# A change to a kernel

A Trainium2 kernel in raw Bass. Each change is traced through the code before it is run; then its result is given, and at the end why.

## The inputs

From the reference program:

~~~python
kernel_name = 'mk_sandwich_d1_jaxref_r8_809da3'
~~~

The reference program's inputs, by name, type and shape:

~~~text
L0_attn_x: float32 [16, 512, 128]
L0_attn_Wq: float32 [128, 128]
L0_attn_bq: float32 [128]
L0_attn_Wk: float32 [128, 128]
L0_attn_bk: float32 [128]
L0_attn_Wv: float32 [128, 128]
L0_ffn_wqkv: float32 [2, 128, 1536]
L0_ffn_q_scale: float32 [2, 64]
L0_ffn_k_scale: float32 [2, 64]
L0_ffn_wo: float32 [2, 512, 128]
L0_ffn_ln_g: float32 [2, 128]
L0_ffn_ln_b: float32 [2, 128]
L0_ffn_w1: float32 [2, 128, 682]
L0_ffn_b1: float32 [2, 682]
L0_ffn_w2: float32 [2, 341, 128]
L0_ffn_b2: float32 [2, 128]
~~~

## The kernel

This version passes the check below. Parts that the changes do not touch are left out, as marked.

~~~python
from contextlib import ExitStack
from itertools import count
import numpy as np
import concourse.bass as bass
from concourse import mybir
F32 = mybir.dt.float32
BF16 = mybir.dt.bfloat16
F32R = mybir.dt.float32r
I32 = mybir.dt.int32
ALU = mybir.AluOpType
ACT = mybir.ActivationFunctionType
AXX = mybir.AxisListType.X
P = 128
SEQS, SEQ, DIM = 16, 512, 128
TILES = SEQ // P
NT = SEQS * TILES
DEPTH, HEADS, DH, WIN = 2, 8, 64, 64
INNER = HEADS * DH
PAIRS = HEADS // 2
HID = DIM * 4 * 2 // 3
CH = 3
HC = (HID + CH) // CH
HL = HID - (CH - 1) * HC
GAMMA = 0.96875
EPS = 1e-5
MASKED = -1e30
RSQRT_SEED = float(0x5F3759DF)
NEWTON = 3
NEWTON_STEPS = 3 + 3 * NEWTON
E_GROUP = 4
WAITS = 16
def shape_constants():
    p = np.arange(P)
    ident = np.eye(P, dtype=np.float32)
    shift = np.zeros((P, 5, P), np.float32)
# ... lines 36 to 42 left out
    decay = np.where(e >= 0, np.power(np.float32(GAMMA), np.maximum(e, 0)), 0).astype(np.float32)
    half = np.arange(0, DH, 2, dtype=np.float32)
# ... lines 45 to 49 left out
    scale = np.power(base[None, :], power[:, None]).astype(np.float32)
    scale = np.concatenate([scale, scale], axis=-1)
    cos, sin = np.cos(freqs), np.sin(freqs)
    sign = np.where(np.arange(DH) < DH // 2, -1.0, 1.0).astype(np.float32)
    rot = np.stack([8.0 * cos * scale, 8.0 * sin * sign * scale, cos / scale, sin * sign / scale])
    rot = rot.reshape(4, TILES, P, DH).transpose(2, 1, 0, 3)
# ... lines 56 to 58 left out
    ok[:, :, :WIN] = k >= q
    ok[:, :, WIN:] = k <= q
    ok[0, :WIN, :WIN] = False
    mask = np.where(ok, 0.0, MASKED).astype(np.float32)
# ... lines 63 to 68 stand in the diff
class Tile:
    def __init__(self, layer, batch, j):
        self.layer, self.batch, self.slot = layer, batch + j // TILES, j % TILES
        self.n = self.batch * TILES + self.slot
    def back(self, k):
        return Tile(self.layer, self.batch, self.slot - k)
    def there(self):
        return not isinstance(self.n, int) or 0 <= self.n < NT
    def at(self, n):
# ... lines 78 to 83 stand in the diff
    with eng.Fori(1, SEQS - 1) as b:
        for j in range(1, TILES + 1):
            body(Tile(layer, b, j))
# ... lines 87 to 99 left out
class Newton:
    def __init__(self, dve, nc, sem, base, v, half, y, tmp):
        self.dve, self.nc, self.sem, self.base = dve, nc, sem, base
        self.v, self.half, self.y, self.tmp = v, half, y, tmp
    def seed(self):
        v = self.nc.vector
        v.tensor_scalar(self.half, self.v, -0.5, None, ALU.mult).then_inc(self.sem, 1)
        v.tensor_scalar(self.tmp.bitcast(I32), self.v.bitcast(I32), 1, None, ALU.logical_shift_right).then_inc(self.sem, 1)
    def guess(self):
        self.dve.wait_ge(self.sem, self.base + 2)
        self.nc.vector.tensor_scalar(self.y.bitcast(I32), self.tmp.bitcast(I32), -1.0, RSQRT_SEED,
                                     ALU.mult, ALU.add).then_inc(self.sem, 1)
    def square(self, k):
        self.dve.wait_ge(self.sem, self.base + 3 + 3 * k)
        self.nc.vector.tensor_tensor(self.tmp, self.y, self.y, ALU.mult).then_inc(self.sem, 1)
    def times_v(self, k):
        self.dve.wait_ge(self.sem, self.base + 4 + 3 * k)
        self.nc.vector.tensor_tensor(self.tmp, self.tmp, self.half, ALU.mult).then_inc(self.sem, 1)
    def update(self, k):
        self.dve.wait_ge(self.sem, self.base + 5 + 3 * k)
        self.nc.vector.scalar_tensor_tensor(out=self.y, in0=self.tmp, scalar=1.5, in1=self.y,
                                            op0=ALU.add, op1=ALU.mult).then_inc(self.sem, 1)
    def whole(self):
        self.seed()
        self.guess()
        for k in range(NEWTON):
# ... lines 126 to 132 stand in the diff
        def sem(name):
            return ctx.enter_context(nc.semaphore(name))
        x1 = sb("x1", [P, NT, DIM])
# ... lines 136 to 141 stand in the diff
        mask_b = sb("mask_b", [P, 8 * P], BF16)
        wq_s, wk_s, wv_s = sb("wq_s", [P, P]), sb("wk_s", [P, P]), sb("wv_s", [P, P])
# ... lines 144 to 155 left out
        wqkv_s = sb("wqkv_s", [P, 3 * INNER])
        wqkv_hl = sb("wqkv_hl", [P, 2, 3 * INNER])
# ... lines 158 to 176 stand in the diff
        va = sb("va", [P, TILES, HEADS, DH])
        vb = sb("vb", [P, TILES, HEADS, DH])
        psum_p, rsum = sb("psum_p", [P, HEADS]), sb("rsum", [P, HEADS])
# ... lines 180 to 189 left out
        h_diff = sb("h_diff", [P, 2, NT])
        norm = sb("norm", [P, 2, NT, 2])
        norm0 = sb("norm0", [P, SEQS])
# ... lines 193 to 199 stand in the diff
        setup_done, bf16_ready = sem("setup_done"), sem("bf16_ready")
        x_st, o_st, f_st = sem("x_st"), sem("o_st"), sem("f_st")
# ... lines 202 to 206 left out
        on_ready, x1_ready = sem("on_ready"), sem("x1_ready")
        stream = sem("stream")
# ... lines 209 to 220 stand in the diff
        h_st, h_step, mom_ready, mom_moved = sem("h_st"), sem("h_step"), sem("mom_ready"), sem("mom_moved")
        f_newt, norm_own, norm_moved, norm_ready = sem("f_newt"), sem("norm_own"), sem("norm_moved"), sem("norm_ready")
        w1_hi, w1_lo, hn_scaled = sem("w1_hi"), sem("w1_lo"), sem("hn_scaled")
        hn_ready, hnT_done, hnT_in = sem("hn_ready"), sem("hnT_done"), sem("hnT_in")
# ... lines 225 to 232 stand in the diff
            return t[:, bass.ds(s * TILES, TILES), :]
        x_v = x.rearrange("(b t p) d -> b p t d", t=TILES, p=P)
# ... lines 235 to 237 left out
        def _(sp):
            for s in range(SEQS):
                if s:
                    sp.wait_ge(x_in, 16 * s)
                nc.sync.dma_start(seq_rows(x1, s), x_v[s]).then_inc(x_in, 16)
                if s == 1:
                    nc.sync.dma_start(wqkv_s[:, :], wqkv[0]).then_inc(attn_w_in, 16)
                    nc.sync.dma_start(wo_s[:, :, :], wo[0].rearrange("(c p) n -> p c n", p=P)).then_inc(attn_w_in, 16)
                    nc.sync.dma_start(qks_s[:, :, :], qks[0]).then_inc(attn_w_in, 16)
                    nc.sync.dma_start(shift_s[:, :, :], shift.rearrange("p (a n) -> p a n", a=5)).then_inc(tables_in, 16)
# ... lines 248 to 259 stand in the diff
                if m < E_GROUP - 1:
                    sp.wait_ge(e_sum, k * (E_GROUP - 1) + m + 1)
                else:
                    sp.wait_ge(e_pool, k + 1)
                nc.sync.dma_start(out_v[s], seq_rows(x1, s)).then_inc(stored, 16)
            sp.wait_ge(stored, 16 * SEQS)
        @block.gpsimd
        def _(pool):
            for i, (part, value) in enumerate((
                (hT[:, :, 0:1], 0.0),
                (vb[0:WIN, 0], 0.0),
# ... lines 271 to 276 stand in the diff
            def split_wqkv(n):
                pool.wait_ge(wqkv_hi, n)
                nc.gpsimd.tensor_tensor(wqkv_hl[:, 1, :].bitcast(F32R), wqkv_s[:, :], wqkv_hl[:, 0, :],
                                        ALU.subtract).then_inc(wqkv_lo, 1)
            def ret(s, n):
                if n == 4:
                    split_wqkv(1)
                if on(n, 0):
# ... lines 285 to 287 left out
                    nc.gpsimd.tensor_tensor(xn[:, :, :], seq_rows(x1, s), rstd[:, 0, :].unsqueeze(2).to_broadcast([P, TILES, P]),
                                            ALU.mult).then_inc(x_scaled, 1)
                    pool.wait_ge(x_scaled, s + 1)
                    nc.gpsimd.tensor_tensor(xn[:, :, :], xn[:, :, :], nbias[:, 0, :].unsqueeze(2).to_broadcast([P, TILES, P]),
                                            ALU.add).then_inc(xn_ready, 1)
                if on(n, 3):
                    r = s - 3
                    pool.wait_ge(on_ready, r + 1)
# ... lines 296 to 332 stand in the diff
                    if not on(n, 0):
                        return
                    xs = seq_rows(xf, s).rearrange("p t (a d) -> p (t a) d", a=2)
# ... lines 336 to 355 left out
            with pool.Fori(0, SEQS // E_GROUP) as k:
# ... lines 357 to 359 left out
                nc.gpsimd.tensor_tensor(seq_rows(xf, s), seq_rows(xf, s), scalars(4), ALU.mult).then_inc(e_own, 1)
                pool.wait_ge(e_own, 2 * k + 1)
                nc.gpsimd.tensor_tensor(seq_rows(xf, s), seq_rows(xf, s), scalars(5), ALU.add).then_inc(e_own, 1)
                pool.wait_ge(e_own, 2 * k + 2)
                nc.gpsimd.tensor_tensor(seq_rows(x1, s), seq_rows(x1, s), seq_rows(xf, s), ALU.add).then_inc(e_pool, 1)
        @block.scalar
        def _(act):
            nc.scalar.dma_start(wq_s[:, :], wq).then_inc(ret_w_in, 16)
            nc.scalar.dma_start(wk_s[:, :], wk).then_inc(ret_w_in, 16)
            nc.scalar.dma_start(wv_s[:, :], wv).then_inc(ret_w_in, 16)
# ... lines 370 to 375 stand in the diff
                nc.scalar.dma_start(qks_s[:, :, :], qks[l]).then_inc(attn_w_in, 16)
            def load_ffn(l):
                nc.scalar.dma_start(w1_s[:, :], w1[l]).then_inc(ffn_w_in, 16)
                nc.scalar.dma_start(w2_s[:, :, :], w2[l]).then_inc(ffn_w_in, 16)
                nc.scalar.dma_start(b1_s[:, :, :], b1[l]).then_inc(ffn_w_in, 16)
                nc.scalar.dma_start(lgb_s[:, :], lgb[l]).then_inc(ffn_w_in, 16)
            act.wait_ge(ret_w_in, 16 * N_RET_W)
            act.wait_ge(setup_done, SETUPS)
            def split_wqkv(n):
                act.wait_ge(attn_w_in, 16 * N_ATTN_W * n)
                nc.scalar.activation(wqkv_hl[:, 0, :].bitcast(F32R), wqkv_s[:, :], ACT.Copy).then_inc(wqkv_hi, 1)
            def normalise(dst, src, k):
                for i in range(TILES):
                    last = nc.scalar.activation(dst(i), src(i), ACT.Identity,
                                                bias=nbias[:, k, i:i + 1], scale=rstd[:, k, i:i + 1])
                return last
            def ret(s, n):
# ... lines 393 to 407 left out
                if on(n, 2):
# ... lines 409 to 412 left out
                    nc.scalar.activation(rv[:, :], ps[:, 3, :], ACT.Copy).then_inc(rv_in, 1)
                act.wait_ge(var_ready, s + 1)
                nc.scalar.activation(std[:, :, :], mv[:, :, :, 1], ACT.Sqrt, bias=eps_s[:, 0:1]).then_inc(std_ready, 1)
# ... lines 416 to 420 left out
                    normalise(lambda i: on_s[:, i, :], lambda i: ps[:, 7, i * P:(i + 1) * P], 1).then_inc(on_ready, 1)
                if on(n, 4):
# ... lines 423 to 439 stand in the diff
                    if t.back(1).there():
# ... lines 441 to 495 stand in the diff
                act.wait_ge(x_attn, NT * (l + 1))
                load_attn(1 - l)
                act.wait_ge(norm_ready, 2 * l + 1)
                def ffn(s, n):
                    g = l * SEQS + s
                    def gelu(c):
                        r = g - 2
                        act.wait_ge(w1_done, CH * r + c + 1)
                        rows = HC if c < CH - 1 else HL
                        if c >= 2 or past(n, 3):
                            act.wait_ge(u_ready, CH * r + c - 1)
                        nc.scalar.activation(gl[0:rows, c % 2, :], ps[0:rows, 3 + 2 * (c % 2), :], ACT.Gelu,
                                             bias=b1_s[0:rows, 1, c:c + 1]).then_inc(gelu_done, 1)
# ... lines 509 to 513 left out
                    if on(n, 1):
# ... lines 515 to 517 left out
                        for part, dst, src in ((slice(64, P), slice(0, 1), norm0[64:P, bass.ds(s - 1, 1)]),
# ... lines 519 to 522 left out
                            last = nc.scalar.activation(hnT[part, dst], src, ACT.Identity,
                                                        bias=lgb_s[part, 1:2], scale=lgb_s[part, 0:1])
# ... lines 525 to 544 left out
        def _(dve):
# ... lines 546 to 559 left out
            def ret(s, n):
# ... lines 561 to 583 left out
                if on(n, 2):
                    r = s - 2
                    if n == 2:
                        dve.wait_ge(consts_in, 16 * N_CONSTS)
# ... lines 588 to 590 left out
                    for j in range(TILES):
                        w = SEQ - j * P
                        src = ps[:, 4 + j, 0:w] if j < 3 else ps[:, 6, 2 * P:3 * P]
                        last = nc.vector.tensor_tensor(sT[:, j, 0:w], src, decay_s[:, 0:w], ALU.mult)
                    last.then_inc(decayed, 1)
# ... lines 596 to 601 stand in the diff
                for w in range(2):
                    sc = qks_s[:, w, :].unsqueeze(1).to_broadcast([P, TILES, DH])
                    nc.vector.tensor_tensor(tab[:, :, 0, w, :], rot_s[:, :, 2 * w, :], sc, ALU.mult)
# ... lines 605 to 609 left out
                def moments(part):
                    a, b = (q * TILES for q in PARTS[part])
                    own = H_STEPS * (2 * l + part)
                    dve.wait_ge(h_st, NT * l + b)
# ... lines 614 to 622 left out
                def roots(part):
                    a, b = (q * TILES for q in PARTS[part])
                    own = H_STEPS * (2 * l + part)
                    total, diff, var, half, y, tmp = (e_tmp[:, i, a:b] for i in range(6))
# ... lines 627 to 636 left out
                    nc.vector.scalar_tensor_tensor(out=var, in0=diff, scalar=1.0 / 16, in1=var, op0=ALU.mult,
                                                   op1=ALU.add).then_inc(h_step, 1)
                    dve.wait_ge(h_step, own + 5)
                    Newton(dve, nc, f_newt, NEWTON_STEPS * (2 * l + part), var, half, y, tmp).whole()
                    dve.wait_ge(f_newt, NEWTON_STEPS * (2 * l + part + 1))
                    nc.vector.tensor_copy(norm[:, 0, a:b, 0], y)
                    nc.vector.scalar_tensor_tensor(out=norm[:, 1, a:b, 0], in0=total, scalar=-0.25, in1=y,
                                                   op0=ALU.mult, op1=ALU.mult).then_inc(norm_own, 1)
                def neighbours(part):
# ... lines 646 to 648 left out
                    nc.vector.tensor_copy(norm[:, :, a * TILES:b * TILES, 1],
# ... lines 650 to 656 stand in the diff
                            if h.back(1).there():
                                dve.wait_ge(pn_ready, 2 * h.back(1).done() - 1 + a)
                            part = slice(a * PAIRS, (a + 1) * PAIRS)
                            nc.vector.reciprocal(rsum[:, part], psum_p[:, part]).then_inc(rsum_ready, 1)
                    def maxima(a):
                        if e.there():
# ... lines 663 to 722 stand in the diff
                        nc.vector.bn_stats(h_stats[:, 0, w.n, :], xf[:, w.n, 0:64])
                        nc.vector.bn_stats(h_stats[:, 1, w.n, :], xf[:, w.n, 64:P]).then_inc(h_st, 1)
                    if t.at(NT + 1):
# ... lines 726 to 728 left out
                dve.wait_ge(ffn_w_in, 16 * N_FFN_W * (l + 1))
                def ffn(s, n):
                    g = l * SEQS + s
                    if on(n, 2):
                        r = g - 2
                        for c in range(CH):
# ... lines 735 to 737 left out
                            rows = HC if c < CH - 1 else HL
# ... lines 739 to 763 left out
            total, diff, var, half, y, nb = (e_tmp[:, i, :] for i in range(6))
# ... lines 765 to 785 left out
        def _(pe):
# ... lines 787 to 789 left out
            mm = nc.tensor.matmul
            def ret(s, n):
# ... lines 792 to 821 left out
                if on(n, 2):
# ... lines 823 to 826 left out
                    for j in range(TILES):
                        w = SEQ - j * P
                        dst = ps[:, 4 + j, 0:w] if j < 3 else ps[:, 6, 2 * P:3 * P]
                        last = mm(dst, rk[:, j * P:(j + 1) * P], rq[:, j * P:SEQ], start=True, stop=True)
# ... lines 831 to 837 stand in the diff
                pe.wait_ge(wqkv_lo, l + 1)
                def shifted(part, src, kinds, to_next):
# ... lines 840 to 842 left out
                    frm, to = slots if to_next else slots[::-1]
# ... lines 844 to 851 left out
                def move_moments(part):
# ... lines 853 to 856 left out
                    else:
                        pe.wait_ge(rotated, NT * (l + 1))
                    shifted(part, h_mom[:, 1, :, a:b], 2, True).then_inc(mom_moved, 1)
                def move_scalars(part):
# ... lines 861 to 864 left out
                    mm(ps[:, 0, count:count + b - a], shift_s[:, 4, :],
                       norm[:, 1, a * TILES:b * TILES, 0].rearrange("p (s t) -> p s t", t=TILES)[:, :, 0],
                       start=True, stop=True).then_inc(norm_moved, 1)
# ... lines 868 to 897 stand in the diff
                        if o.back(1).there():
                            pe.wait_ge(oT_in, o.back(1).done())
                        for i in range(HEADS):
                            j, par = i % 2 * PAIRS + i // 2, i % 2
                            for half, values in enumerate((vb, va)):
                                q = slice(half * WIN, (half + 1) * WIN)
# ... lines 904 to 909 stand in the diff
                        move_scalars(0)
# ... lines 911 to 956 stand in the diff
                        for i in range(PAIRS):
                            last = mm(ps[:, 2, 2 * P:3 * P], oT[:, i * P:(i + 1) * P], wo_s[:, i, :], start=(i == 0), stop=(i == PAIRS - 1))
                        last.then_inc(wo_done, 1)
                tile_steps(pe, l, 4, step)
                def ffn(s, n):
                    g = l * SEQS + s
                    def w1_product(c):
                        r = g - 2
                        rows = HC if c < CH - 1 else HL
# ... lines 966 to 1005 left out
def kernel(L0_attn_x, L0_attn_Wq, L0_attn_bq, L0_attn_Wk, L0_attn_bk, L0_attn_Wv, L0_ffn_wqkv, L0_ffn_q_scale,
# ... lines 1007 to 1010 left out
    b1 = np.zeros((DEPTH, 2, CH * HC), np.float32)
    b1[:, :, 0:HID] = a(L0_ffn_b1).reshape(DEPTH, 2, HID)
    w2 = np.concatenate([a(L0_ffn_w2), a(L0_ffn_b2)[:, None, :]], axis=1)
    qks = np.stack([a(L0_ffn_q_scale), a(L0_ffn_k_scale)], axis=1)
# ... lines 1015 to 1037 left out
~~~

## The check

Each version is built for the chip and then run in the instruction-level simulator with its race detector on. The run must end, and the outputs must be finite and agree with the reference within bounds. A version can fail by a data race, a semaphore race, a deadlock, NaN or inf, wrong values, a read of memory that it has not written, or a refusal by the build. The simulator fills memory that was never written with NaN and refuses most reads of bytes that still belong to an earlier tile.

## Change 1, to the kernel above

~~~diff
--- before.py
+++ after.py
@@ -63,6 +63,7 @@
     mask = np.tile(mask, (1, 1, 4)).transpose(1, 0, 2)
     return {
         "ident": ident, "shift": shift.reshape(P, 5 * P), "decay": decay,
+        "ident2": np.tile(np.eye(WIN, dtype=np.float32), (2, 2)),
         "rot": np.ascontiguousarray(rot.reshape(P, TILES * 4 * DH), dtype=np.float32),
         "mask": np.ascontiguousarray(mask.reshape(P, 8 * P)),
     }
@@ -78,6 +79,10 @@
         return isinstance(self.n, int) and self.n == n
     def done(self, per=1):
         return (self.layer * NT + self.n + 1) * per
+    def pair(self):
+        return self.layer * (NT // 2) + self.batch * (TILES // 2) + self.slot // 2 + 1
+    def opens_pair(self):
+        return self.slot % 2 == 0 and self.there()
 def tile_steps(eng, layer, lag, body):
     for j in range(TILES + 1):
         body(Tile(layer, 0, j))
@@ -126,7 +131,7 @@
             self.square(k)
             self.times_v(k)
             self.update(k)
-def build(nc, x, wq, wk, wv, bqk, wqkv, qks, wo, lgb, w1, b1, w2, ident, shift, decay, rot, mask, out):
+def build(nc, x, wq, wk, wv, bqk, wqkv, qks, wo, lgb, w1, b1, w2, ident, shift, decay, ident2, rot, mask, out):
     with ExitStack() as ctx:
         def sb(name, shape, dt=F32):
             return ctx.enter_context(nc.sbuf_tensor(name, shape, dt))
@@ -136,6 +141,7 @@
         xf = sb("xf", [P, NT, DIM])
         id_f = sb("id_f", [P, P])
         id_b = sb("id_b", [P, P], BF16)
+        id2_f, id2_b = sb("id2_f", [P, P]), sb("id2_b", [P, P], BF16)
         shift_s = sb("shift_s", [P, 5, P])
         decay_s = sb("decay_s", [P, SEQ])
         rot_s = sb("rot_s", [P, TILES, 4, DH])
@@ -158,19 +164,21 @@
         wo_s = sb("wo_s", [P, INNER // P, P])
         qks_s = sb("qks_s", [P, 2, DH])
         tab = sb("tab", [P, TILES, 2, 2, DH])
-        xstage = sb("xstage", [P, 2, 2, P])
+        xpair = sb("xpair", [P, 2, 2, P])
         hT = sb("hT", [P, 2, SEQ + 1])
         sq = sb("sq", [P, 2 * INNER])
-        ss = sb("ss", [P, 16])
-        rn = sb("rn", [P, 16])
-        nt_half, nt_tmp = sb("nt_half", [P, 16]), sb("nt_tmp", [P, 16])
+        ss = sb("ss", [P, 16, 2])
+        ln_v = sb("ln_v", [P, 16])
+        root = sb("root", [P, 16, 5])
+        step_s = sb("step_s", [P, 16, 2])
+        norms = sb("norms", [P, TILES, 16, 2])
         sT = sb("sT", [P, TILES, SEQ])
         qk_c, qk_s = sT[:, 0:2, :], sT[:, 2:4, :]
         qk_sum = sb("qk_sum", [P, 2, INNER])
-        qk = sb("qk", [P, 2, INNER])
+        gl_s = sb("gl_s", [P, 2, SEQ])
         qT = sb("qT", [P, INNER])
         kT = sb("kT", [P, PAIRS, SEQ])
-        smax = sb("smax", [P, HEADS])
+        nbig = sb("nbig", [P, HEADS])
         prob = sb("prob", [P, HEADS, P])
         mask_f = prob[:, :, :].rearrange("p h c -> p (h c)")
         pT = sb("pT", [P, HEADS, P])
@@ -193,7 +201,7 @@
         hn = xn
         hnT = sb("hnT", [P, SEQ + 1])
         hnT_hl = sb("hnT_hl", [P, 2, SEQ])
-        gl = qk[0:HC]
+        gl = gl_s[0:HC]
         u = sb("u", [P, CH, SEQ])
         ps = ctx.enter_context(nc.psum_tensor("ps", [P, 8, 512], F32))
         consts_in, tables_in, ret_w_in, x_in = sem("consts_in"), sem("tables_in"), sem("ret_w_in"), sem("x_in")
@@ -209,12 +217,14 @@
         attn_w_in, ffn_w_in = sem("attn_w_in"), sem("ffn_w_in")
         tab_ready = sem("tab_ready")
         wqkv_hi, wqkv_lo = sem("wqkv_hi"), sem("wqkv_lo")
-        xstaged, x_lo, xT_done, hT_ready = sem("xstaged"), sem("x_lo"), sem("xT_done"), sem("hT_ready")
+        xpair_in = [sem(f"xpair_in{k}") for k in range(2)]
+        xT_done, hT_hi, hT_lo = sem("xT_done"), sem("hT_hi"), sem("hT_lo")
         qk_done, v_done, squared, v_in = sem("qk_done"), sem("v_done"), sem("squared"), sem("v_in")
         vb_in = [sem(f"vb_in{j}") for j in range(TILES)]
-        rotated, summed, ss_raw, ss_ready, newt = (sem(n) for n in ("rotated", "summed", "ss_raw", "ss_ready", "newt"))
-        qk_ready, qkT_done, qkT_in = sem("qk_ready"), sem("qkT_done"), sem("qkT_in")
-        s_done, smax_done, p_ready = sem("s_done"), sem("smax_done"), sem("p_ready")
+        rotated, summed, ss_raw, ss_ready = (sem(n) for n in ("rotated", "summed", "ss_raw", "ss_ready"))
+        ln_done, root_seed, step_t, step_done, rn_ready = (sem(n) for n in ("ln_done", "root_seed", "step_t", "step_done", "rn_ready"))
+        k_ready, qkT_done, qT_in, kT_in = sem("k_ready"), sem("qkT_done"), sem("qT_in"), sem("kT_in")
+        s_done, smax_raw, nbig_ready, p_ready = sem("s_done"), sem("smax_raw"), sem("nbig_ready"), sem("p_ready")
         pT_done, pT_in, pv_done = sem("pT_done"), sem("pT_in"), sem("pv_done")
         rsum_ready, pn_ready, oT_in = sem("rsum_ready"), sem("pn_ready"), sem("oT_in")
         wo_done, x_attn = sem("wo_done"), sem("x_attn")
@@ -225,8 +235,8 @@
         hnT_hi, hnT_lo = sem("hnT_hi"), sem("hnT_lo")
         w1_done, gelu_done, u_ready, w2_done = sem("w1_done"), sem("gelu_done"), sem("u_ready"), sem("w2_done")
         e_st, e_newt, e_nb, e_bias, e_own, e_sum, e_pool, stored = (sem(n) for n in ("e_st", "e_newt", "e_nb", "e_bias", "e_own", "e_sum", "e_pool", "stored"))
-        N_CONSTS, N_TABLES, N_RET_W, N_ATTN_W, N_FFN_W = 2, 3, 4, 3, 4
-        SETUPS = 5
+        N_CONSTS, N_TABLES, N_RET_W, N_ATTN_W, N_FFN_W = 3, 3, 4, 3, 4
+        SETUPS = 8
         H_STEPS = 5
         PARTS = ((0, SEQS - 1), (SEQS - 1, SEQS))
         def seq_rows(t, s):
@@ -248,12 +258,23 @@
                     nc.sync.dma_start(rot_s[:, :, :, :], rot.rearrange("p (t a d) -> p t a d", t=TILES, a=4)).then_inc(tables_in, 16)
                     nc.sync.dma_start(mask_f, mask).then_inc(tables_in, 16)
             with sp.Fori(0, DEPTH) as l:
+                sp.wait_ge(stream, SEQS * (l + 1) - 1)
+                def fetch(t):
+                    if t.opens_pair():
+                        nc.sync.dma_start(xpair[:, t.slot // 2], xf[:, bass.ds(t.n, 2), :]).then_inc(xpair_in[t.slot // 2], 16)
                 def step(t):
+                    if t.at(2):
+                        sp.wait_ge(stream, SEQS * (l + 1))
                     if t.there():
+                        ahead = t.back(-2)
+                        if ahead.opens_pair() and not t.at(0):
+                            sp.wait_ge(xT_done, ahead.pair() - 2)
                         sp.wait_ge(v_in, t.done())
                         nc.sync.dma_start(vb[WIN:P, t.slot], va[0:WIN, t.slot]).then_inc(vb_in[t.slot], 16)
                         if t.slot < TILES - 1:
                             nc.sync.dma_start(vb[0:WIN, t.slot + 1], va[WIN:P, t.slot]).then_inc(vb_in[t.slot + 1], 16)
+                        fetch(ahead)
+                fetch(Tile(l, 0, 0))
                 tile_steps(sp, l, 0, step)
             for s in range(SEQS):
                 k, m = divmod(s, E_GROUP)
@@ -271,6 +292,9 @@
                 (u[96:P, CH - 1, :], 1.0),
                 (eps_s[:, :], EPS),
                 (mv[:, :, :, :], 1.0),
+                (ss[:, :, 1:2], 1e-24),
+                (root[:, :, 4:5], -0.5),
+                (step_s[:, :, 1:2], 1.5),
             )):
                 nc.gpsimd.memset(part, value).then_inc(setup_done, 1)
                 pool.wait_ge(setup_done, i + 1)
@@ -296,37 +320,24 @@
                     nc.gpsimd.tensor_tensor(seq_rows(x1, r), seq_rows(x1, r), on_s[:, :, :], ALU.add).then_inc(x1_ready, 1)
             seq_steps(pool, 4, ret)
             with pool.Fori(0, DEPTH) as l:
-                def split(t):
-                    if t.there():
-                        pool.wait_ge(xstaged, t.done())
-                        nc.gpsimd.tensor_tensor(xstage[:, t.slot % 2, 1, :], xf[:, t.n, :], xstage[:, t.slot % 2, 0, :],
-                                                ALU.subtract).then_inc(x_lo, 1)
                 def step(t):
-                    following = t.back(-1)
-                    h = t.back(3)
+                    h, b = t.back(3), t.back(1)
                     if h.there():
                         for a in range(2):
                             pool.wait_ge(rsum_ready, 2 * h.done() - 1 + a)
                             part = prob[:, a * PAIRS:(a + 1) * PAIRS, :]
                             nc.gpsimd.tensor_tensor(part, part, rsum[:, a * PAIRS:(a + 1) * PAIRS].unsqueeze(2).to_broadcast(
                                 [P, PAIRS, P]), ALU.mult).then_inc(pn_ready, 1)
-                    t = t.back(1)
-                    if t.there():
-                        pool.wait_ge(rotated, t.done())
-                        if t.back(1).there():
-                            pool.wait_ge(qk_ready, t.back(1).done(2))
+                    if b.there():
+                        pool.wait_ge(rotated, b.done())
+                        if b.back(1).there():
+                            pool.wait_ge(qkT_done, b.back(1).done(2))
                         nc.gpsimd.tensor_tensor(qk_sum[:, :, :], qk_c[:, :, :], qk_s[:, :, :], ALU.add).then_inc(summed, 1)
-                        pool.wait_ge(summed, t.done())
-                        pool.wait_ge(newt, t.done(NEWTON_STEPS))
-                        if t.back(1).there():
-                            pool.wait_ge(qkT_done, t.back(1).done(2))
-                        for w in range(2):
-                            nc.gpsimd.tensor_tensor(
-                                qk[:, w, :].rearrange("p (h d) -> p h d", d=DH),
-                                qk_sum[:, w, :].rearrange("p (h d) -> p h d", d=DH),
-                                rn[:, w * HEADS:(w + 1) * HEADS].unsqueeze(2).to_broadcast([P, HEADS, DH]), ALU.mult).then_inc(qk_ready, 1)
-                    split(following)
-                split(Tile(l, 0, 0))
+                        pool.wait_ge(summed, b.done())
+                        pool.wait_ge(rn_ready, b.done())
+                        ks = qk_sum[:, 1, :].rearrange("p (h d) -> p h d", d=DH)
+                        nc.gpsimd.tensor_tensor(ks, ks, norms[:, b.slot, HEADS:2 * HEADS, 1:2].to_broadcast([P, HEADS, DH]),
+                                                ALU.mult).then_inc(k_ready, 1)
                 tile_steps(pool, l, 3, step)
                 def ffn(s, n):
                     g = l * SEQS + s
@@ -370,6 +381,7 @@
             nc.scalar.dma_start(bqk_s[:, :], bqk).then_inc(ret_w_in, 16)
             nc.scalar.dma_start(id_f[:, :], ident).then_inc(consts_in, 16)
             nc.scalar.dma_start(decay_s[:, :], decay).then_inc(consts_in, 16)
+            nc.scalar.dma_start(id2_f[:, :], ident2).then_inc(consts_in, 16)
             def load_attn(l):
                 nc.scalar.dma_start(wqkv_s[:, :], wqkv[l]).then_inc(attn_w_in, 16)
                 nc.scalar.dma_start(wo_s[:, :, :], wo[l].rearrange("(c p) n -> p c n", p=P)).then_inc(attn_w_in, 16)
@@ -423,17 +435,19 @@
                     r = s - 4
                     normalise(lambda i: xf[:, r * TILES + i, :], lambda i: x1[:, r * TILES + i, :], 2).then_inc(stream, 1)
             seq_steps(act, 4, ret)
-            act.wait_ge(bf16_ready, 2)
+            act.wait_ge(bf16_ready, 3)
             with act.Fori(0, DEPTH) as l:
+                nc.scalar.preload_act_table_set("natural_log_exp_and_others")
                 act.wait_ge(stream, SEQS * (l + 1) - 1)
                 def exponentials(t, a):
-                    act.wait_ge(smax_done, 2 * t.done() - 1 + a)
+                    act.wait_ge(nbig_ready, 2 * t.done() - 1 + a)
                     if t.back(1).there():
                         act.wait_ge(pT_done, 2 * t.back(1).done() - 1 + a)
                     for i in range(PAIRS):
-                        j = a * PAIRS + i
+                        j, head = a * PAIRS + i, 2 * i + a
                         last = nc.scalar.activation(prob[:, j, :], ps[:, 3 + a, i * P:(i + 1) * P], ACT.Exp,
-                                                    bias=smax[:, j:j + 1], accum_out=psum_p[:, j:j + 1])
+                                                    bias=nbig[:, j:j + 1], scale=norms[:, t.slot, head, 1:2],
+                                                    accum_out=psum_p[:, j:j + 1])
                     last.then_inc(p_ready, 1)
                 def fetch_pT(t, a):
                     act.wait_ge(pT_done, 2 * t.done() - 1 + a)
@@ -441,55 +455,50 @@
                         act.wait_ge(pv_done, t.back(1).done())
                     nc.scalar.activation(pT[:, a * PAIRS:(a + 1) * PAIRS, :], ps[:, 5 + a, :].rearrange("p (h q) -> p h q", q=P),
                                          ACT.Copy).then_inc(pT_in, 1)
-                def stage(t):
-                    if t.there():
-                        if t.back(2).there():
-                            act.wait_ge(xT_done, t.back(2).done())
-                        nc.scalar.activation(xstage[:, t.slot % 2, 0, :].bitcast(F32R), xf[:, t.n, :], ACT.Copy).then_inc(xstaged, 1)
                 def step(t):
                     b, e, h, o = t.back(1), t.back(2), t.back(3), t.back(4)
                     if t.at(2):
                         act.wait_ge(stream, SEQS * (l + 1))
                         load_ffn(l)
+                    if b.there():
+                        if b.back(1).there():
+                            act.wait_ge(ss_raw, b.back(1).done())
+                        for w in range(2):
+                            act.wait_ge(qk_done, 2 * b.done() - 1 + w)
+                            nc.scalar.activation(sq[:, w * INNER:(w + 1) * INNER], ps[:, w, :], ACT.Square).then_inc(squared, 1)
+                    if h.there():
+                        exponentials(h, 1)
                     if e.there():
                         act.wait_ge(qkT_done, 2 * e.done() - 1)
                         if e.back(1).there():
                             act.wait_ge(s_done, e.back(1).done(2))
-                        nc.scalar.activation(qT[:, :], ps[:, 5, :], ACT.Copy).then_inc(qkT_in, 1)
-                        act.wait_ge(qkT_done, e.done(2))
-                        nc.scalar.activation(kT[:, :, e.slot * P:(e.slot + 1) * P],
-                                             ps[:, 6, :].rearrange("p (i n) -> p i n", n=P), ACT.Copy).then_inc(qkT_in, 1)
-                    if h.there():
-                        exponentials(h, 1)
+                        nc.scalar.activation(qT[:, :], ps[:, 5, :], ACT.Copy).then_inc(qT_in, 1)
                     if b.there():
                         act.wait_ge(v_done, b.done())
                         if b.back(3).there():
                             act.wait_ge(pv_done, b.back(3).done())
                         nc.scalar.activation(va[:, b.slot, :, :], ps[:, 2, :].rearrange("p (h d) -> p h d", d=DH), ACT.Copy).then_inc(v_in, 1)
+                        act.wait_ge(ss_ready, b.done())
+                        nc.scalar.activation(ln_v[:, :], root[:, :, 3], ACT.Ln).then_inc(ln_done, 1)
+                        act.wait_ge(ln_done, b.done())
+                        nc.scalar.activation(root[:, :, 1:3], ln_v[:, :].unsqueeze(2).to_broadcast([P, 16, 2]), ACT.Exp,
+                                             scale=-0.5).then_inc(root_seed, 1)
                     if o.there():
                         act.wait_ge(pv_done, o.done())
                         if o.back(1).there():
                             act.wait_ge(wo_done, o.back(1).done())
                         nc.scalar.activation(oT[:, :], ps[:, 7, :], ACT.Copy).then_inc(oT_in, 1)
+                    if t.opens_pair():
+                        act.wait_ge(xT_done, t.pair())
+                        c = t.slot * P
+                        nc.scalar.activation(hT[0:64, 0, c:c + 2 * P].bitcast(F32R), ps[0:64, 2, 0:2 * P], ACT.Copy)
+                        nc.scalar.activation(hT[64:P, 0, c + 1:c + 2 * P + 1].bitcast(F32R), ps[64:P, 2, 0:2 * P],
+                                             ACT.Copy).then_inc(hT_hi, 1)
                     if h.there():
                         fetch_pT(h, 0)
-                    if t.there():
-                        act.wait_ge(xT_done, t.done())
-                        c = t.slot * P
-                        both = ps[:, 2, 0:2 * P].rearrange("p (a n) -> p a n", a=2)
-                        nc.scalar.activation(hT[0:64, :, c:c + P].bitcast(F32R), both[0:64], ACT.Copy)
-                        nc.scalar.activation(hT[64:P, :, c + 1:c + P + 1].bitcast(F32R), both[64:P], ACT.Copy).then_inc(hT_ready, 1)
+                        fetch_pT(h, 1)
                     if e.there():
                         exponentials(e, 0)
-                    if h.there():
-                        fetch_pT(h, 1)
-                    stage(t.back(-1))
-                    if t.there():
-                        act.wait_ge(qk_done, t.done())
-                        if t.back(1).there():
-                            act.wait_ge(ss_raw, t.back(1).done())
-                        nc.scalar.activation(sq[:, :].rearrange("p (a n) -> p a n", a=2), ps[:, 0:2, :], ACT.Square).then_inc(squared, 1)
-                stage(Tile(l, 0, 0))
                 tile_steps(act, l, 4, step)
                 act.wait_ge(ffn_w_in, 16 * N_FFN_W * (l + 1))
                 nc.scalar.activation(w1_hl[:, 0, :].bitcast(F32R), w1_s[:, :], ACT.Copy).then_inc(w1_hi, 1)
@@ -596,6 +605,7 @@
             seq_steps(dve, 4, ret)
             dve.wait_ge(tables_in, 16 * N_TABLES)
             nc.vector.tensor_copy(id_b[:, :], id_f[:, :]).then_inc(bf16_ready, 1)
+            nc.vector.tensor_copy(id2_b[:, :], id2_f[:, :]).then_inc(bf16_ready, 1)
             nc.vector.tensor_copy(mask_b[:, :], mask_f).then_inc(bf16_ready, 1)
             with dve.Fori(0, DEPTH) as l:
                 dve.wait_ge(attn_w_in, 16 * N_ATTN_W * (l + 1))
@@ -650,7 +660,7 @@
                                           ps[:, 0, 0:count].rearrange("p (a n) -> p a n", a=2))
                     nc.vector.tensor_copy(norm0[:, a:b], ps[:, 0, count:count + b - a]).then_inc(norm_ready, 1)
                 def step(t):
-                    h = t.back(3)
+                    b, e, h, o, w = t.back(1), t.back(2), t.back(3), t.back(4), t.back(5)
                     def invert(a):
                         if h.there():
                             dve.wait_ge(p_ready, 2 * h.done() - 1 + a)
@@ -663,60 +673,62 @@
                             dve.wait_ge(s_done, 2 * e.done() - 1 + a)
                             if e.back(1).there():
                                 dve.wait_ge(p_ready, 2 * e.back(1).done() - 1 + a)
-                            nc.vector.tensor_reduce(out=smax[:, a * PAIRS:(a + 1) * PAIRS],
+                            heads = norms[:, e.slot, a:HEADS:2, :]
+                            nc.vector.tensor_reduce(out=heads[:, :, 0],
                                                     in_=ps[:, 3 + a, :].rearrange("p (h c) -> p h c", c=P),
-                                                    axis=AXX, op=ALU.max, negate=True).then_inc(smax_done, 1)
+                                                    axis=AXX, op=ALU.max, negate=True).then_inc(smax_raw, 1)
+                            dve.wait_ge(smax_raw, 2 * e.done() - 1 + a)
+                            nc.vector.tensor_reduce(out=nbig[:, a * PAIRS:(a + 1) * PAIRS], in_=heads,
+                                                    axis=AXX, op=ALU.mult).then_inc(nbig_ready, 1)
+                    def rotate(dst, k, w, to, frm, n):
+                        return nc.vector.tensor_tensor(
+                            dst[:, w, :].rearrange("p a (h d) -> p a h d", d=DH)[:, :, :, to:to + n],
+                            ps[:, w, :].rearrange("p a (h d) -> p a h d", d=DH)[:, :, :, frm:frm + n],
+                            tab[:, b.slot, k, w, to:to + n].unsqueeze(2).to_broadcast([P, w.stop - w.start, HEADS, n]), ALU.mult)
+                    half = DH // 2
                     invert(0)
-                    b = t.back(1)
-                    e = t.back(2)
                     if b.there():
-                        dve.wait_ge(squared, b.done())
-                        nc.vector.tensor_reduce(out=ss[:, :], in_=sq[:, :].rearrange("p (h d) -> p h d", d=DH),
-                                                axis=AXX, op=ALU.add).then_inc(ss_raw, 1)
                         if b.back(1).there():
                             dve.wait_ge(summed, b.back(1).done())
-                        root = Newton(dve, nc, newt, b.back(1).done(NEWTON_STEPS), ss[:, :], nt_half[:, :], rn[:, :], nt_tmp[:, :])
-                        def rotate(dst, k, w, to, frm, n):
-                            return nc.vector.tensor_tensor(
-                                dst[:, w, :].rearrange("p a (h d) -> p a h d", d=DH)[:, :, :, to:to + n],
-                                ps[:, w, :].rearrange("p a (h d) -> p a h d", d=DH)[:, :, :, frm:frm + n],
-                                tab[:, b.slot, k, w, to:to + n].unsqueeze(2).to_broadcast([P, w.stop - w.start, HEADS, n]), ALU.mult)
-                        half = DH // 2
-                        rotate(qk_c, 0, slice(0, 1), 0, 0, DH)
+                        for a in range(2):
+                            dve.wait_ge(squared, 2 * b.done() - 1 + a)
+                            rotate(qk_c, 0, slice(a, a + 1), 0, 0, DH)
+                        nc.vector.tensor_reduce(out=ss[:, :, 0], in_=sq[:, :].rearrange("p (h d) -> p h d", d=DH),
+                                                axis=AXX, op=ALU.add).then_inc(ss_raw, 1)
                         dve.wait_ge(ss_raw, b.done())
-                        nc.vector.tensor_scalar(ss[:, :], ss[:, :], 1e-24, None, ALU.max).then_inc(ss_ready, 1)
-                        rotate(qk_c, 0, slice(1, 2), 0, 0, DH)
-                        dve.wait_ge(ss_ready, b.done())
-                        root.seed()
+                        nc.vector.tensor_reduce(out=root[:, :, 3], in_=ss[:, :, :], axis=AXX, op=ALU.max).then_inc(ss_ready, 1)
                     invert(1)
+                    if e.there():
+                        dve.wait_ge(qkT_done, e.done(2))
+                        nc.vector.tensor_copy(kT[:, :, e.slot * P:(e.slot + 1) * P],
+                                              ps[:, 6, :].rearrange("p (i n) -> p i n", n=P)).then_inc(kT_in, 1)
                     if b.there():
                         rotate(qk_s, 1, slice(0, 2), 0, half, half)
-                        if b.back(1).there():
-                            dve.wait_ge(qk_ready, b.back(1).done(2))
-                        root.guess()
                         rotate(qk_s, 1, slice(0, 2), half, 0, half).then_inc(rotated, 1)
-                        root.square(0)
+                        dve.wait_ge(root_seed, b.done())
+                        nc.vector.tensor_reduce(out=step_s[:, :, 0], in_=root[:, :, 1:5], axis=AXX, op=ALU.mult).then_inc(step_t, 1)
+                        dve.wait_ge(step_t, b.done())
+                        nc.vector.tensor_reduce(out=root[:, :, 0], in_=step_s[:, :, :], axis=AXX, op=ALU.add).then_inc(step_done, 1)
+                    if t.opens_pair():
+                        dve.wait_ge(hT_hi, t.pair())
+                        c = t.slot * P
+                        for rows, k in ((slice(0, 64), 0), (slice(64, P), 1)):
+                            last = nc.vector.tensor_tensor(hT[rows, 1, c + k:c + k + 2 * P].bitcast(F32R), ps[rows, 2, 0:2 * P],
+                                                           hT[rows, 0, c + k:c + k + 2 * P], ALU.subtract)
+                        last.then_inc(hT_lo, 1)
+                    if b.there():
+                        dve.wait_ge(step_done, b.done())
+                        nc.vector.tensor_reduce(out=norms[:, b.slot, :, 1], in_=root[:, :, 0:2], axis=AXX,
+                                                op=ALU.mult).then_inc(rn_ready, 1)
                     maxima(0)
-                    if b.there():
-                        root.times_v(0)
-                        root.update(0)
-                        for k in range(1, NEWTON):
-                            root.square(k)
-                            root.times_v(k)
-                            root.update(k)
+                    maxima(1)
                     if t.at(NT + 2):
                         roots(0)
                     if t.at(NT + 3):
                         neighbours(0)
-                    if not t.there():
-                        maxima(1)
-                    o = t.back(4)
                     if o.there():
                         dve.wait_ge(wo_done, o.done())
                         nc.vector.tensor_tensor(xf[:, o.n, :], xf[:, o.n, :], ps[:, 2, 2 * P:3 * P], ALU.add).then_inc(x_attn, 1)
-                    if t.there():
-                        maxima(1)
-                    w = t.back(5)
                     if w.there():
                         dve.wait_ge(x_attn, w.done())
                         take_wait()
@@ -831,7 +843,7 @@
                     last.then_inc(ret_s_done, 1)
             seq_steps(pe, 4, ret)
             pe.wait_ge(tables_in, 16 * N_TABLES)
-            pe.wait_ge(bf16_ready, 2)
+            pe.wait_ge(bf16_ready, 3)
             with pe.Fori(0, DEPTH) as l:
                 pe.wait_ge(stream, SEQS * (l + 1) - 1)
                 pe.wait_ge(attn_w_in, 16 * N_ATTN_W * (l + 1))
@@ -868,30 +880,18 @@
                 def step(t):
                     d, b, h, o = t.back(2), t.back(1), t.back(3), t.back(4)
                     if b.there():
-                        pe.wait_ge(hT_ready, b.done())
+                        pe.wait_ge(hT_lo, b.pair())
                         if b.back(1).there():
                             pe.wait_ge(rotated, b.back(1).done())
-                            pe.wait_ge(squared, b.back(1).done())
                         c = b.slot * P
-                        for banks, done in (((0, 1), qk_done), ((2,), v_done)):
-                            if banks == (2,) and b.back(4).there():
+                        for w in range(3):
+                            if w == 2 and b.back(4).there():
                                 pe.wait_ge(x_attn, b.back(4).done())
                             for x_part, w_part in ((0, 0), (0, 1), (1, 0)):
-                                for w in banks:
-                                    last = mm(ps[:, w, :], hT[:, x_part, c:c + P].bitcast(F32R),
-                                              wqkv_hl[:, w_part, w * INNER:(w + 1) * INNER].bitcast(F32R),
-                                              start=(x_part + w_part == 0), stop=(x_part == 1))
-                            last.then_inc(done, 1)
-                    if t.at(2):
-                        pe.wait_ge(stream, SEQS * (l + 1))
-                    if d.there():
-                        for w in range(2):
-                            pe.wait_ge(qk_ready, 2 * d.done() - 1 + w)
-                            if d.back(2).there():
-                                pe.wait_ge(pT_in, 2 * d.back(2).done() - 1 + w)
-                            for i in range(PAIRS):
-                                last = nc.tensor.transpose(ps[:, 5 + w, i * P:(i + 1) * P], qk[:, w, i * P:(i + 1) * P], id_f[:, :])
-                            last.then_inc(qkT_done, 1)
+                                last = mm(ps[:, w, :], hT[:, x_part, c:c + P].bitcast(F32R),
+                                          wqkv_hl[:, w_part, w * INNER:(w + 1) * INNER].bitcast(F32R),
+                                          start=(x_part + w_part == 0), stop=(x_part == 1))
+                            last.then_inc(v_done if w == 2 else qk_done, 1)
                     if o.there():
                         pe.wait_ge(pT_in, o.done(2))
                         pe.wait_ge(vb_in[o.slot], (16 if o.slot == 0 else 32) * (o.layer * SEQS + o.batch + 1))
@@ -904,6 +904,17 @@
                                 last = mm(ps[par * DH:(par + 1) * DH, 7, i // 2 * P + q.start:i // 2 * P + q.stop],
                                           values[:, o.slot, i, :], pT[:, j, q], start=True, stop=True)
                         last.then_inc(pv_done, 1)
+                    if d.there():
+                        for w in range(2):
+                            if w:
+                                pe.wait_ge(k_ready, d.done())
+                            else:
+                                pe.wait_ge(summed, d.done())
+                            if d.back(2).there():
+                                pe.wait_ge(pT_in, 2 * d.back(2).done() - 1 + w)
+                            for i in range(PAIRS):
+                                last = nc.tensor.transpose(ps[:, 5 + w, i * P:(i + 1) * P], qk_sum[:, w, i * P:(i + 1) * P], id_f[:, :])
+                            last.then_inc(qkT_done, 1)
                     if t.at(NT + 2):
                         move_moments(0)
                     if t.at(NT + 3):
@@ -911,46 +922,53 @@
                     def transpose_p(a):
                         if h.there():
                             if d.there():
-                                pe.wait_ge(qkT_in, 2 * d.done() - 1 + a)
+                                if a:
+                                    pe.wait_ge(kT_in, d.done())
+                                else:
+                                    pe.wait_ge(qT_in, d.done())
                             pe.wait_ge(pn_ready, 2 * h.done() - 1 + a)
                             for i in range(PAIRS):
                                 last = nc.tensor.transpose(ps[:, 5 + a, i * P:(i + 1) * P], prob[:, a * PAIRS + i, :], id_f[:, :])
                             last.then_inc(pT_done, 1)
                     def scores():
                         if d.there():
-                            pe.wait_ge(qkT_in, d.done(2))
-                            v = 1 if d.slot else 0
-                            for par in range(2):
+                            pe.wait_ge(qT_in, d.done())
+                            pe.wait_ge(kT_in, d.done())
+                            rows = [slice(par * DH, (par + 1) * DH) for par in range(2)]
+                            for par, r in enumerate(rows):
                                 if d.back(1).there():
                                     pe.wait_ge(p_ready, 2 * d.back(1).done() - 1 + par)
-                                mm(ps[:, 3 + par, :], id_b[:, :], mask_b[:, v * 512:(v + 1) * 512], start=True, stop=False,
-                                   skip_group_check=True)
+                                if d.slot == 0:
+                                    mm(ps[:, 3 + par, :], id_b[:, :], mask_b[:, 0:512], start=True, stop=False, skip_group_check=True)
+                                else:
+                                    mm(ps[:, 3 + par, :], id2_b[r, :], mask_b[r, 512:1024], start=True, stop=False,
+                                       skip_group_check=True)
                             for i in range(PAIRS):
                                 for half in range(2):
                                     first = d.slot == 0 and half == 0
                                     lo = d.slot * P + (0 if first else (half - 1) * WIN)
                                     hi = d.slot * P + (half + 1) * WIN
-                                    for par in range(2):
-                                        r = slice(par * DH, (par + 1) * DH)
+                                    for par, r in enumerate(rows):
                                         last = mm(ps[half * WIN:(half + 1) * WIN, 3 + par, (i + 1) * P - (hi - lo):(i + 1) * P],
                                                   qT[r, i * P + half * WIN:i * P + (half + 1) * WIN], kT[r, i, lo:hi],
                                                   start=False, stop=(i == PAIRS - 1), skip_group_check=True)
                                         if i == PAIRS - 1 and half == 1:
                                             last.then_inc(s_done, 1)
                     transpose_p(0)
-                    scores()
-                    if t.there():
-                        pe.wait_ge(x_lo, t.done())
+                    if t.opens_pair():
                         if t.back(1).there():
                             pe.wait_ge(v_in, t.back(1).done())
-                        nc.tensor.transpose(ps[:, 2, 0:P], xstage[:, t.slot % 2, 0, :], id_f[:, :])
-                        nc.tensor.transpose(ps[:, 2, P:2 * P], xstage[:, t.slot % 2, 1, :], id_f[:, :]).then_inc(xT_done, 1)
+                        pe.wait_ge(xpair_in[t.slot // 2], 16 * (t.layer * SEQS + t.batch + 1))
+                        for i in range(2):
+                            last = nc.tensor.transpose(ps[:, 2, i * P:(i + 1) * P], xpair[:, t.slot // 2, i, :], id_f[:, :])
+                        last.then_inc(xT_done, 1)
                     transpose_p(1)
+                    scores()
                     if o.there():
                         pe.wait_ge(oT_in, o.done())
-                        if t.there():
-                            pe.wait_ge(hT_ready, t.done())
-                        elif b.there():
+                        if t.opens_pair():
+                            pe.wait_ge(hT_lo, t.pair())
+                        if b.there():
                             pe.wait_ge(v_in, b.done())
                         if o.back(1).there():
                             pe.wait_ge(x_attn, o.back(1).done())
~~~

### Trace

1. The diff, in order.
- Constants: `ident2` [128,128] is added; `Tile` gains `pair()` and `opens_pair()`; `build` gains a parameter.
- SBUF: `id2_f`, `id2_b`, `xpair`, `ln_v`, `root`, `step_s`, `norms`, `gl_s`, `nbig` are added; `xstage`, `rn`, `nt_*`, `qk`, `smax` go; `ss` becomes [P,16,2].
- Semaphores: a new set; `N_CONSTS` 3, `SETUPS` 8.
- SP fetches pairs of `xf` tiles into `xpair`.
- Pool: three memsets; `split` goes; K is scaled in place.
- ACT: Ln/Exp root, squares per bank, pair copy of hT, exp with scale.
- DVE: a Newton step by reductions, kT copy, hT low part, `nbig`.
- PE: QKV per bank, transposes of `qk_sum`, id2 mask, pair transposes.

2. Setup. The printed tuple gains three entries, and `SETUPS` goes 5 to 8. `root[:, :, 4:5]`, `ss[:, :, 1:2]` and `step_s[:, :, 1:2]` are memset before ACT passes `setup_done`. DVE reads them only after `squared`, which follows ACT's wait. `consts_in` gets three DMAs of 16, and DVE waits 48 at n == 2; `id2_f` is read later by DVE. `bf16_ready` reaches 3, and ACT and PE wait for 3. `mask_f` aliases `prob`; ACT's wait of 3 includes the mask copy only if all three incremented, so that holds.

3. SP pairs. `fetch(Tile(l,0,0))` runs after `stream >= 16(l+1)-1`: DMA of tiles 0,1 into half 0. Step 0: ahead is `t.back(-2)` with slot 2, batch 0, which is there and opens a pair; `not t.at(0)` is false, so no wait; after `v_in >= 1` half 1 is fetched. In layer 1, is half 1 free? Its last reader is the transpose of pair 32 of layer 0, long finished behind `stream` of layer 1? `v_in` of layer 1 tile 0 comes after PE work of layer 1, so it is ordered through PE. For half 0 the fetch at layer 1 start follows SP's own `v_in` of tile 63, whose QKV waited on `hT_lo` of pair 32, after `xT_done`. Ordered.
Step 2: ahead is slot 4, batch 0. Does `ahead.n` work? Tile's constructor normalises: batch + 4//4 = 1, slot 0, n = 4 only if `back` keeps that. `pair()` = 0+2+0+1 = 3, wait `xT_done >= 1`: pair 1 was read from half 0. Fetch into half 0, count 16*2. PE for tile 4 waits `xpair_in[0] >= 16*(0+1+1)=32`. Agrees. Layer 1: 16*(16+b+1). Each half gets 16 fetches per layer. Agrees.

4. Loop edges of SP. `tile_steps` takes tiles 0..4 statically, a Fori over b in 1..14 with j 1..4, then a left-out tail. In the loop with j=4 (slot 0 of batch b+1), ahead slot 2; j=2, ahead is slot 4, batch b+1, slot 0: `ahead.n` is symbolic. For b = 14, j=2: n = 58+2 = 60, still in range. In the tail, t = 62: ahead 64 is not there, so no wait or fetch. `t.at(2)` waits `stream >= 16(l+1)`: sequence 15 is fetched later, so ordered; sequence 14 and below are covered by 15.
Symbolic `t.there()` is true for any non-integer n; t.back(4) in the loop is at least tile 5-4 = 1. Good.

5. Does the fetch see final `xf`? In layer 1, `stream` is set by the ffn path, as the passing code's ACT read relied on. In layer 0, ACT's `normalise` increments `stream` on its last activation; earlier ones on the same queue complete in order.

6. Deadlock over SP. At step t SP waits `v_in` of t, done by ACT at step t+1. The fetch of pair opening t+2 follows, and PE needs it at its step t+2. ACT's `v_in` of t in step t+1 needs PE QKV at step t+1. PE at step t+1 goes on to step t+2 without a cycle. PE step 2 `opens_pair` waits `v_in >= 2` (tile 1), but tile 1's QKV is at PE step 2 start, before it; ACT step 2 copies v before it waits `xT_done`. No cycle. PE step 2 also waits `xpair_in[1]`, fetched at SP step 0 after `v_in >= 1`. Fine.

7. Bank 2. At step t even, the x transposes write cols 0:256 after v of t-1 is read; `wo` writes 256:384 after `hT_lo >= t.pair()` and `v_in`. The first group's start clears bits of bank 2; transposes overwrite. x_attn of o read bank 2 cols 256:384 by DVE: QKV w==2 waits `x_attn` of b.back(4), i.e. tile t-5, the last `wo` product at step t-1. So QKV's bank 2 write is ordered after DVE. The x transposes come later still. DVE reads of bank 2 in `hT_lo` and ACT reads for `hT_hi`: DVE waits `hT_hi`, so they do not meet. For odd t QKV of b waits `hT_lo >= b.pair()`, ordered after both reads. For even t, the bank 2 write for b odd also satisfied. Good.

8. hT overlap. Pair c columns 0..255 for rows 0:64, and +1 for 64:128. QKV for tile b reads `c:c+P` on all rows, col c on rows 64: from the previous tile's last column. For slot 0 column 0 must be the shift's zero? `hT[:, :, 0:1]` is memset to 0 once; rows 0:64 col 0 are overwritten, rows 64: stay 0. Writing pair 2 (slot 2) at step 2 while QKV of tile 1 at the same step reads rows 64: up to col 255: the write begins at 257 for those rows and 256 for the others. Disjoint. Writing slot 0 of the next sequence at step 4: readers of cols 0..256 were tiles 0, 1, 2; tile 2 (c = 256) reads col 256 on rows 64:, written by pair at 1..256. QKV of tile 2 was step 3, before `xT_done` on PE at step 4. PE completes in order, per the Trainium skill's TensorE page. Closed.

9. The squares and rotation on banks 0,1. ACT Square of w waits `qk_done` 2*done-1+w. DVE rotate waits `squared` 2*done-1+a, so ACT's read of bank a precedes DVE's. But `rotate(qk_s, ...slice(0,2))` follows `squared` both. PE then waits `rotated` for the next. PE no longer waits `squared`, implied by `rotated`. `sq` overwritten after `ss_raw` of the previous. `qk_c`/`qk_s` rewritten after `summed`. Good.
While PE writes bank 1, ACT reads bank 0: separate banks.

10. Root buffers. DVE writes `root[:,:,3]` = max(ss,1e-24). Writer of tile b after previous readers: ACT Ln of b-1, and DVE step. DVE saw `root_seed` of b-1, which follows Ln. ACT writes columns 1:3 for b: prior reader is DVE's `step_t` and final product `root[:, :, 0:2]` of b-1 with `rn_ready`. ACT waits `ss_ready` of b, issued by DVE after those on its queue; was the DVE product complete? DVE is strict FIFO, and between lie waited `smax_raw`; the completion of `ss_ready` follows on the in-order engine. The product: y*y... columns 1..4 = y, y, v, -0.5 gives -0.5vy²; plus 1.5; times column 1 gives y(1.5-0.5vy²). Correct. ln of 1e-24 is about -55, exp(27.6)=1e12, finite.
`ln_v` is rewritten after `root_seed` was ... same ACT engine, ordered by later waits on DVE's chain.

11. `norms` [P,4,16,2]: column 1 is rn for 16 heads, column 0 holds -max. For e: `heads = norms[:, e.slot, a:HEADS:2, :]`, heads a, a+2.. ; j = a*4+i maps to head 2i+a. Matches. nbig = -max * rn_q; exp(rn_q*s - rn_q*max). The negative mask -1e30*rn stays finite here: with rn up to 1e12, 1e30·1e12 = 1e42 would overflow, but only where q is zero or nearly so; data norms are not. The max is never masked since the diagonal is allowed. The mask in scores is scaled by rn_q, still hugely negative. K rows are scaled by rn_k; q unscaled. Correct.
`norms` slot reuse: slot rewritten at b+4; ACT's exponentials for e read slots at steps t+2 (a=0) and t+3 (a=1). Tile b+4 is written by DVE at step b+5 after root_seed of b+4 by ACT at step b+5, and ACT's reads came earlier. Pool's read: DVE b+1 waits `summed` of b and so on, ordered by later ones.

12. Waits of e's `maxima`: reads column 1 of e, written by `rn_ready` at the previous step on DVE itself. `maxima(0)` comes after at least one instruction between, and `dve.wait_ge(s_done)` depends through `k_ready`, which waited `rn_ready`. So ordered. `nbig` rewritten after `p_ready` of e-1 for the same a; ACT's bias reader is that. Good.

13. PE transposes of `qk_sum`. Q waits `summed`, K waits `k_ready`. Pool scales K in place; Q untouched, no conflict. Pool's next sum waits `qkT_done` of both. Bank 5/6 waits `pT_in` of d-2; both the earlier step's pT fetch. `transpose_p(a)` waits `qT_in`/`kT_in`: bank 5 read by ACT, bank 6 by DVE. ACT's wait order: step t: exponentials(h,1) needs `pT_done` of h-1, PE step t-1, fine. qT needs PE's d transposes, which need `pT_in` of d-2 = tile t-4, fetched at ACT step t-1. `summed` of d: Pool step t-1, needing rotated. Fine. PE PV before this waits `pT_in >= o.done(2)`, ACT step t-1.

14. kT on DVE: rewriting slot e needs prior reads by scores of e-3 (and e-4). DVE's `kT` write carries no `s_done` wait, but DVE at step t-1 waited `s_done` of e-1 in maxima. Ordered. kT across sequences: slot 0 rewritten when previous slot 3 scores are done; that is e-1, at step t-1. Good. ACT's qT waits `s_done` of e-1.
DVE order in step: `hT_hi` wait needs ACT `xT_done`, needing PE `transpose_p(0)`, which needs `qT_in` and `pn_ready` of h, a=0. Pool pn needs `rsum_ready` from `invert(0)`, at step start. ACT before hT_hi waits `ss_ready`, DVE earlier. `pv_done`, earlier on PE. `root_seed` before `hT_hi`: ACT root seed precedes. Pool: h both halves first; a=1 needs invert(1), DVE after `ss_ready`, needs `p_ready` of h,1: ACT exponentials(h,1), after squares in ACT; squares wait PE QKV. DVE `squared` fine. Pool then k of b after `rn_ready`, DVE later than `hT_hi`. `hT_hi` needs no k of b. No cycle.

15. Scores after `transpose_p(1)`: needs `pn_ready` h,1; fine. fetch_pT(h,1) precedes exponentials(e,0), which needs s_done. PE `oT_in` then: ACT copies oT before; `wo` waits `hT_lo` then `v_in`. DVE's `x_attn` after maxima. DVE `maxima(1)` of e waits `p_ready` of e-1,1 = h, done. All acyclic.

16. Mask by id2: for d.slot != 0, `id2_b[r,:]` has 64 rows as stationary, K=64, M=128: out[m] = mask[r, m mod 64 row]. For par 0 rows 0:64, for par 1 rows 64:128. So out rows 64:128 with par 0 repeat mask rows 0:64. In each window query q in 64, row p: the key index k of 128 with q = p mod 64 is natural, since the windows are 64 wide. Lines 56 to 58 are left out, but `ok[0, :WIN, :WIN]` and `ok[:, :, :WIN] = k >= q` over 128 rows imply window-relative q, so both halves equal for variant 1.
Row tiles: par 0 uses rows 0:64 writing bank 3, par 1 rows 64:128 writing bank 4. Then the score matmuls have r = par, bank 3+par: one row tile per bank. For slot 0 the full-height mask matmul precedes by a whole-array tile, overlapping the row groups. The two 64-row tiles never share a bank, so the PSUM page's warning on row tiles is kept.

17. PV reads `vb`, `va` unchanged. `gl_s` is a separate buffer; `gl = gl_s[0:HC]`, shape [HC,2,512] equals `qk`'s. The ones row for `w2`'s bias row sits in `u[96:P]`, not `gl`. Space: removed xstage 2048, qk 4096, rn/nt 192, ss 64, smax 32 bytes; added xpair 2048, gl_s 4096, id2 768, ss 128, ln_v 64, root 320, step_s 128, norms 512, nbig 32: growth about 1.7 KB. The full total cannot be formed.

18. Operand legality. `reduce` with mult over AXX and in-place strides are fp32. ACT's Exp input broadcast with step 0 is a plain read. `to_broadcast` on `norms[:, b.slot, 8:16, 1:2]` is [P,8,1] to [P,8,64]. `hT` low: inputs PSUM `ps[rows]` and SBUF hT, one PSUM input, same quadrant. F32R reads of hT follow rounding writes on both parts; x_part 1 is written as F32R. PE transposes of `xpair` are fp32.
The Ln and Exp set: `preload_act_table_set("natural_log_exp_and_others")` is a named set the ScalarE page lists with both. Square and Copy are filler; a switch would cost only time.

19. The move helpers on bank 0 at NT+2: `move_moments` waits `rotated >= NT*(l+1)`, which follows `squared`. Layer turnover: PE's QKV of tile 64 has b.back(1) with integer n=-1, not there, so bank 0 and 1 rely on `norm_ready` and ffn waits, partly left out. ACT's first `sq` write at layer 1 follows layer 0's `ss_raw` by the whole ffn.

20. Weighing: no open fault was found. The riskiest access is the in-place K scale and its PE read, closed by `pe.wait_ge(k_ready, d.done())` and `pool.wait_ge(qkT_done, b.back(1).done(2))`; next is the `xpair` refill, closed by `sp.wait_ge(xT_done, ahead.pair() - 2)`. The remaining risk is the left-out edge lines and accuracy of the single Newton step on Ln/Exp. The forecast is a pass.

Verdict before the run: it passes the check (chance of passing: 71 in 100).

### Result

The version failed with a data race.

~~~text
PsumBankConflict: PSUM bank conflict (core 0): PE WRITE(ps) and the earlier Activation READ(ps) both use PSUM bank 2, partitions 0-31, and nothing orders them: the earlier instruction is Activation instruction #225 and engine PE is only synchronized with Activation instructions through #224.
Prior Instruction I-969 : ACT Activation wait:S[v_done]>=R[Activation_tmp_958] out=[dt.float32@va_set:[[2048, 128], [1, 512]]] in=[dt.float32@ps_set+1024:[[4096, 128], [1, 512]], 0, 1, 0] func=ActivationFunctionType.Copy  update:S[v_in]++1
Current Instruction I-4091 :  PE Matmult out=[dt.float32@ps_set+1024:[[4096, 128], [1, 512]]] in=[dt.float32r@wqkv_hl_set+1024:[[3072, 128], [1, 512]], dt.float32r@hT_set+128:[[1026, 128], [1, 128]]] start_tensor_calc=True stop_tensor_calc=False tile_size=(128, 128) tile_position=(0, 0) 
~~~

## Trying a fix

PE's first V matmul of a tile writes bank 2 (`ps_set+1024`) while ACT's V copy, #225, may still read it; PE has seen ACT only through #224. `hT_set+128` gives slot 1, so this is tile 1, at PE step 2. ACT copies tile 0 at step 1. PE's step 1 has no `v_in` wait: `t.opens_pair()` is false, and so is `o.there()`. Step 2's transposes come after its QKV. The old code transposed every tile and waited `v_in` each time; moving that under `if t.opens_pair():` set this off. Tile 3, at step 4, has the same gap. From step 5 the `wo` block covers odd steps. A repair must order each V product after the preceding tile's copy. The wait at the V product covers both tiles and leaves Q and K free.

~~~diff
--- before.py
+++ after.py
@@ -886,4 +886,6 @@
                         c = b.slot * P
                         for w in range(3):
+                            if w == 2 and b.back(1).there():
+                                pe.wait_ge(v_in, b.back(1).done())
                             if w == 2 and b.back(4).there():
                                 pe.wait_ge(x_attn, b.back(4).done())
~~~

The wait names the copy of tile b-1, so bank 2 is free for tiles 1 and 3 as for all others. ACT makes that copy at its step t-1 from PE work of step t-1 or earlier, so no cycle arises. The SBUF total and the counts stay as they are. The main risk is a second fault behind this one: the left-out layer edges, the new root chain or its accuracy. The other printed bank and buffer handovers were recounted and hold. Chance of passing: 80 in 100.

The patched version passed the check.

The run bears out the cause: with the wait in place the check passes; the patched version was not run on a chip. The patch cures the fault and adds new order only for tiles 1 and 3 of each layer; elsewhere earlier PE waits already cover it. Those two V products give up only an unsafe overlap. In the cause, "each time" is too wide: tile 0's transposes had no `v_in` wait.

## Why change 1 failed

The rule is in the Trainium skill's PSUM page: accesses of two engines to one bank and quadrant must be ordered. Before the change, each tile's transposes on PE, tile 0's apart, waited for `v_in` of `t.back(1)`, one step ahead of the next V product. After the change, from tile 4 on, the `wo` product one step ahead waits for `v_in` of the preceding tile, and `x_attn` of `b.back(4)` follows it; tile 2 is covered by its own pair's transposes. On a chip the page gives an error and wrong data if the accesses overlap; whether they would overlap in time was not run.

The trace in hindsight. Step 7 went wrong. It says "For even t, the bank 2 write for b odd also satisfied." It checked that write against ACT's hT copies and DVE's `x_attn` read, but not against ACT's copy of V into `va`. It credited `v_in` at the even-step transposes and at the `wo` product, without asking which wait covers a tile whose QKV follows an odd step.

Walking PE through its first steps with numbers, guard by guard, would have shown it. In the QKV loop `b.back(4).there()` is false for tiles 0 to 3, and the `v_in` wait under `if o.there()` needs step 4. Step 9's finding that `rotated` implies `squared` holds, but ACT issues the `va` copy after the Squares, so `rotated` does not imply `v_in`.

To carry over. When a per-tile step becomes a per-pair step, list the waits inside it and, for each kind of tile, above all the first few where the `back(k)` guards are false, find which remaining wait orders each reader of a PSUM bank before its next write.
